# A change to a kernel

A Trainium2 kernel in raw Bass. Each change is traced through the code before it is run; then its result is given, and at the end why.

## The inputs

From the reference program:

~~~python
kernel_name = 'mk_adaln_d1_jaxref_r8_cde214'
_drawn_inputs = setup_inputs
def setup_inputs(seed: int=0):
    np.random.seed(seed)
    _w = jnp.asarray
    def _L0_attn_setup():
        import math
        import jax, jax.numpy as jnp
        import numpy as np
        N_HEADS = 16
        D_EMBED = 128
        key = jax.random.key(seed)
        ks = jax.random.split(key, 5)
        b, l, d = (2, 256, D_EMBED)
        return {'x': jax.random.normal(ks[0], (b, l, d), dtype=jnp.float32), 'w_in': jax.random.normal(ks[1], (3 * d, d), dtype=jnp.float32) * 0.02, 'b_in': jax.random.normal(ks[2], (3 * d,), dtype=jnp.float32) * 0.02, 'w_out': jax.random.normal(ks[3], (d, d), dtype=jnp.float32) * 0.02, 'b_out': jax.random.normal(ks[4], (d,), dtype=jnp.float32) * 0.02}
    _L0_attn_in = _L0_attn_setup()
    def _L0_ffn_setup():
        import jax, jax.numpy as jnp
        import numpy as np
        B, S, D, E, F = (2, 256, 128, 14, 256)
        key = jax.random.key(seed)
        k = jax.random.split(key, 4)
        h = jax.random.normal(k[0], (B, S, D), dtype=jnp.float32)
        router_w = jax.random.normal(k[1], (D, E), dtype=jnp.float32) * 0.02
        w1 = jax.random.uniform(k[2], (E, D, F), dtype=jnp.float32, minval=-1.0, maxval=1.0) * float(np.sqrt(6.0 / D))
        w2 = jax.random.uniform(k[3], (E, F, D), dtype=jnp.float32, minval=-1.0, maxval=1.0) * float(np.sqrt(6.0 / F))
        b1 = jnp.zeros((E, F), dtype=jnp.float32)
        b2 = jnp.zeros((E, D), dtype=jnp.float32)
        return {'h': h, 'router_w': router_w, 'w1': w1, 'b1': b1, 'w2': w2, 'b2': b2}
    _L0_ffn_in = _L0_ffn_setup()
    _L0_c = _w((lambda *s: np.random.randn(*s).astype(np.float32) * 0.05)(32, 128))
    _L0_wmod = _w((lambda *s: np.random.randn(*s).astype(np.float32) * 0.05)(128, 6 * 128) * 128 ** (-0.5))
    _d = {'L0_attn_x': _L0_attn_in['x'], 'L0_attn_w_in': _L0_attn_in['w_in'], 'L0_attn_b_in': _L0_attn_in['b_in'], 'L0_attn_w_out': _L0_attn_in['w_out'], 'L0_attn_b_out': _L0_attn_in['b_out'], 'L0_ffn_router_w': _L0_ffn_in['router_w'], 'L0_ffn_w1': _L0_ffn_in['w1'], 'L0_ffn_b1': _L0_ffn_in['b1'], 'L0_ffn_w2': _L0_ffn_in['w2'], 'L0_ffn_b2': _L0_ffn_in['b2'], 'L0_c': _L0_c, 'L0_wmod': _L0_wmod}
    _x0 = _d['L0_attn_x']
    _d['L0_attn_x'] = jax.random.normal(jax.random.fold_in(jax.random.key(seed), 1), (32, 256, 128), dtype=_x0.dtype)
    del _x0
    return _d
def setup_inputs(seed=0):
    import zlib
    import numpy as np
    out = dict(_drawn_inputs(seed))
    spreads = {'L0_ffn_b1': (0.0, 2.0), 'L0_ffn_b2': (0.0, 2.0)}
    factors = {'L0_attn_w_in': 4.175, 'L0_attn_b_in': 8.0, 'L0_attn_w_out': 4.152, 'L0_attn_b_out': 8.0}
    for name, (base, spread) in spreads.items():
        noise = np.random.default_rng([zlib.crc32(name.encode()), seed]).standard_normal(out[name].shape)
        drawn = base * np.exp(spread * noise) if base else spread * noise
        out[name] = jnp.asarray(drawn.astype(out[name].dtype))
    for name, factor in factors.items():
        out[name] = (out[name] * factor).astype(out[name].dtype)
    return out
~~~

## The kernel

This version passes the check below. Parts that the changes do not touch are left out, as marked.

~~~python
from contextlib import ExitStack
import concourse.bass as bass
from concourse import mybir
from concourse.alu_op_type import AluOpType as ALU
F32 = mybir.dt.float32
BF16 = mybir.dt.bfloat16
I32 = mybir.dt.int32
ACT = mybir.ActivationFunctionType
AX_X = mybir.AxisListType.X
ds = bass.ds
P = 128
D = 128
B = 32
L = 256
LT = L // P
T = B * LT
# ... lines 17 to 23 left out
EPS = 1e-5
# ... lines 25 to 34 left out
H2, X2, GW, ID = 0, D, 2 * D, 3 * D
ROW = 3 * D + 1
OUT = D + 1
SLOTS = 16
READ = 4
MORE = 5
ROOMS = SLOTS + MORE
NT = T + E - 1
TURNS = NT // SLOTS
WHOLE = T - (E - 1)
SHARED = NT - WHOLE
# ... lines 46 to 52 stand in the diff
PRIMED = 4
FIRST = 2
LATE = 3
ACT_FIRST = 8
AT_W1, AT_W2, AT_OUT = 2, 4, 5
MAP_TURNED = 8
# ... lines 59 to 68 left out
MODROWS = 4
MOD_GA, MOD_SCALE, MOD_SHIFT, MOD_GB = range(MODROWS)
# ... lines 71 to 75 left out
class Steps:
    def __init__(self, eng, sem, held):
        self.eng, self.sem, self.held, self.n = eng, sem, held, 0
    def then(self, ins):
        self.after(self.did(ins))
    def did(self, ins):
        self.n += 1
        ins.then_inc(self.sem, 1)
        return self.n
    def after(self, n, plain=False):
        self.eng.wait_ge(self.sem, n)
        if plain:
            self.plain()
    def plain(self):
        self.eng.sem_inc(self.held, 1)
class Batch:
    def __init__(self, n):
        self.n = n
    def there(self):
        return 0 <= self.n < B
    def ago(self, j):
        return Batch(self.n - j)
    def slot(self, ring):
        return self.n % ring
    def earlier(self, ring):
        return self.n // ring
    def done(self, ahead=0):
        return min(self.n + 1 + ahead, B)
class Group:
# ... lines 105 to 108 left out
    def at(self, b):
        first = self.tiles.start + LT * self.batches.index(b)
        return slice(first, first + LT)
def group_of(b):
    return Group(b // 2 if b < 2 * PAIRED else b - PAIRED)
PAIRED = 14
GROUPS = B - PAIRED
RING_MOD = 8
RING_ROWS = 6
# ... lines 118 to 128 left out
def over_batches(iteration, drain):
    for k in range(B):
        iteration(Batch(k))
# ... lines 132 to 137 left out
def visits():
    whole_ones, shared_ones = iter(range(WHOLE)), iter(range(SHARED))
    between = WHOLE - FIRST_SHARED + PACKED
# ... lines 141 to 146 left out
VISITS = visits()
AT_VISIT = [q for q, (f, v) in enumerate(VISITS) if f is not None]
def whole_of(q):
    return VISITS[q][0] if 0 <= q < NT else None
def shared_of_visit(q):
# ... lines 152 to 158 stand in the diff
def by_act(q):
    v = shared_of_visit(q)
    return q < ACT_FIRST or (v is not None and v % 2 == 1)
def fetched(q):
    return sum(1 for k in range(q + 1) if not by_act(k)), sum(1 for k in range(q + 1) if by_act(k))
def merged_by(k):
    return min(k + E, 2 * k + 2)
def stores():
    order, packed = [], 0
    for q in range(NT):
        f, v = VISITS[q]
        if f is not None:
            order.append((f, None))
        while packed < PACKED and v is not None and merged_by(packed) == v + 1:
# ... lines 173 to 177 left out
def early_slots(b):
    first = EARLY_STEP * (b.n - EARLY_AT)
    return range(first, first + EARLY_STEP) if 0 <= first < EARLY else ()
def build_adaln_attention_moe(nc, x, w_qkv, b_qk, b_v, w_out, b_out, router_w, w1x, w2, b2, c_t, wmod,
                              ident, before, expert_row, first_row, tile_numbers, token_numbers, out):
    with ExitStack() as ctx:
        def sb(name, shape, dt=F32):
            return ctx.enter_context(nc.sbuf_tensor(name, shape, dt))
        def ps(name, shape, dt=F32):
            return ctx.enter_context(nc.psum_tensor(name, shape, dt))
        def sem(name):
            return ctx.enter_context(nc.semaphore(name))
# ... lines 190 to 193 left out
        early_dram = dram("early_dram", (2, EARLY), I32)
        parts_dram = dram("parts_dram", (2, 2, 3, P, L), BF16)
        table = dram("table", (PAD_AT + ROOM, ROW))
# ... lines 197 to 228 left out
        pad_tile = sb("pad_tile", [P, ROW])
        x_s = sb("x_s", [P, T, D])
        more_rooms = sb("more_rooms", [P, MORE, ROW])
        q_stack = [sb(f"q_stack{p}", [P, HALF, L], BF16) for p in range(2)]
        k_stack = [sb(f"k_stack{p}", [P, HALF, L], BF16) for p in range(2)]
        bn1 = sb("bn1", [P, LT, 6])
# ... lines 235 to 240 stand in the diff
        qk = sb("qk", [P, 2, L])
        rest = sb("rest", [P, 2, L])
        parts = sb("parts", [P, 2, 2, 3, L], BF16)
        neg_max = sb("neg_max", [P, 2, LT * H])
        exp_sum = sb("exp_sum", [P, 2, LT * H])
# ... lines 246 to 248 left out
        mod_b = [sb(f"mod_b{r}", [P, MODROWS, D]) for r in range(RING_MOD)]
        w_gated = sb("w_gated", [P, D])
        opt_t = sb("opt_t", [P, L])
        h_scaled = sb("h_scaled", [P, LT, D])
        h2_t = sb("h2_t", [P, L])
        rows = [sb(f"rows{r}", [P, LT, ROW]) for r in range(RING_ROWS)]
# ... lines 255 to 262 left out
        weight = [sb(f"weight{r}", [P, 2 * LT]) for r in range(2)]
        place = sb("place", [P, 2, 2 * LT, E])
        place_i = [sb(f"place_i{r}", [P, 2 * LT], I32) for r in range(RING_ROWS)]
# ... lines 266 to 294 left out
        early_k = sb("early_k", [EARLY, 2, E])
        early_col = sb("early_col", [EARLY, 4])
        early_out = sb("early_out", [EARLY, 2], I32)
# ... lines 298 to 302 left out
        rows_in = [x_room[:, s * ROW:s * ROW + ROW] for s in range(SLOTS)]
# ... lines 304 to 306 left out
        after_rows = SLOTS * ROW
# ... lines 308 to 325 left out
        map_out = [side_a[0:1, n * NT:n * NT + WHOLE - EARLY] for n in range(2)]
# ... lines 327 to 354 left out
        mod_b_loaded = [sem(f"mod_b_loaded{r}") for r in range(RING_MOD)]
# ... lines 356 to 358 left out
        pool_steps = sem("pool_steps")
# ... lines 360 to 362 left out
        stats = sem("stats")
        rstd_ready = sem("rstd_ready")
# ... lines 365 to 388 left out
        x2_ready = sem("x2_ready")
        xhat2_ready = sem("xhat2_ready")
        h2_ready = sem("h2_ready")
# ... lines 392 to 399 left out
        counted = sem("counted")
        placed = sem("placed")
        weighed = sem("weighed")
        weighted = sem("weighted")
        scattered = [sem(f"scattered{r}") for r in range(RING_ROWS)]
# ... lines 405 to 410 stand in the diff
        merged = sem("merged")
        packed_stored = sem("packed_stored")
        rows_loaded = [sem(f"rows_loaded{s}") for s in range(SLOTS)]
        x_turned = sem("x_turned")
        x_t_ready = sem("x_t_ready")
# ... lines 416 to 430 left out
        def load_many(eng, row, at, n, low, high):
            return nc.values_load_multi_w_load_instructions(
                row[0:1, ds(at, n)], (eng.engine,), min_val=low, max_val=high,
                skip_runtime_bounds_check_because="counts and experts are bounded by the shapes")[1]
        def split_by(eng, steps, b):
            eng.wait_ge(qk_ready, b.done())
# ... lines 437 to 439 left out
            p = b.slot(2)
            steps.plain()
            steps.then(eng.tensor_copy(parts[:, p, :, 0, :], qk[:, :, :]))
            steps.then(eng.tensor_tensor(rest[:, :, :], qk[:, :, :], parts[:, p, :, 0, :], ALU.subtract))
            steps.plain()
# ... lines 445 to 453 left out
        def _(sp):
# ... lines 455 to 463 left out
            sp.dma_start(b_out_s[:, :], b_out.broadcast_to([B, D])).then_inc(w_in_loaded, 16)
            sp.dma_start(router_s[:, :], router_w).then_inc(w_in_loaded, 16)
            load_x(2)
            def store_parts(b):
                p = b.slot(2)
                sp.wait_ge(parts_ready, b.done())
                sp.dma_start(parts_dram[p].rearrange("q s r t -> r (q s) t"),
                             parts[:, p].rearrange("r q s t -> r (q s) t")).then_inc(parts_stored, 16)
            def parts_landed(b):
                sp.wait_ge(parts_stored, 16 * b.n + 16)
                steps.plain()
            def pad_front(n):
                first, end = PADS[n]
                sp.dma_start(table.rearrange("(e r) c -> r e c", r=ROOM)[0:P, first:end, :],
                             pad_tile[:, :].rearrange("p (o c) -> p o c", o=1).broadcast_to([P, end - first, ROW])).then_inc(pad_stored, 16)
# ... lines 479 to 484 left out
            steps.plain()
            load_stacks_by(sp, 0, (0,))
            store_parts(Batch(1))
            parts_landed(Batch(1))
            load_stacks_by(sp, 1, (0, 1))
            load_x(3)
            def load_late(b):
# ... lines 492 to 494 left out
                if 0 <= k < E // 2:
                    e = slice(2 * k, 2 * k + 2)
                    if kind == 0:
                        sp.dma_start(w1x_s[:, e, :], w1x[:, e, :]).then_inc(w_moe_loaded, 16)
                        sp.dma_start(b2_s[:, e, :], b2[:, 2 * k * D:(2 * k + 2) * D].broadcast_to([P, 2 * D])).then_inc(w_moe_loaded, 16)
                    else:
                        sp.dma_start(w2_s[:, e, :, :], w2[:, e, :, :]).then_inc(w_moe_loaded, 16)
            def load_mod(b):
                r = b.slot(RING_MOD)
                sp.dma_start(mod_b[r][:, :, :], mod_rows[ds(b.n, 1), :].broadcast_to([P, MODROWS * D])).then_inc(mod_b_loaded[r], 16)
            early_rows = []
            def load_early(b):
                if b.n == EARLY_AT:
                    sp.wait_ge(early_known, 32)
# ... lines 509 to 515 stand in the diff
                if early_slots(b):
                    load_early(b)
                if b.n == EARLY_AT - 2:
                    sp.wait_ge(early_set, 1)
                    for c in range(2):
                        sp.dma_start(early_dram[c:c + 1, :].rearrange("c k -> k c"), early_out[:, c:c + 1]).then_inc(early_stored, 16)
                if b.n == EARLY_AT - 1:
                    sp.wait_ge(early_stored, 32)
                    sp.dma_start(expert_now[0:1, 0:EARLY], early_dram[0:1, :]).then_inc(early_known, 16)
                    sp.dma_start(tile_row[0:1, 0:EARLY], early_dram[1:2, :]).then_inc(early_known, 16)
# ... lines 526 to 541 left out
                if b.ago(-2).there():
                    parts_landed(b.ago(-2))
                    sp.wait_ge(scored, PAIRS * b.n + PAIRS)
                    load_stacks_by(sp, b.slot(2), (0, 1))
            whole_rows, shared_rows, ends = [None] * EARLY, [], []
            def read_rows():
# ... lines 548 to 553 left out
                whole_rows.extend(load_many(sp, tile_row, EARLY, whole_reload(EARLY), 0, PAD_AT))
# ... lines 555 to 557 left out
            for r in range(RING_ROWS):
                sp.wait_ge(scattered[r], 16 * LT * len(range(r, B, RING_ROWS)))
            def load(j, s, turn):
# ... lines 561 to 564 left out
                if whole_reload(j) and j > EARLY:
# ... lines 566 to 568 left out
                if whole_of(j - ROOMS) is not None:
# ... lines 570 to 574 left out
                row = whole_rows[f] if v is None else shared_rows[v]
# ... lines 576 to 579 left out
            over_tiles(load, EARLY, 0)
            for s in range(SLOTS):
                sp.wait_ge(out_stored[s], 16 * len(range(s, WHOLE, SLOTS)))
            sp.wait_ge(packed_stored, 16 * PACKED)
        @block.gpsimd
        def _(pool):
# ... lines 586 to 588 left out
            pool.memset(eps_s[:, :], EPS).then_inc(consts_set, 1)
# ... lines 590 to 594 left out
            def mod_row(b, r):
                return mod_b[b.slot(RING_MOD)][:, r:r + 1, :].broadcast_to([P, LT, D])
            def root(count):
                pool.wait_ge(stats, count)
                var = mv[:, :, :, 1:2].rearrange("p k t o -> p (k t o)")
                steps.then(pool.tensor_tensor(rstd[:, 0, :], var, eps_s[:, :], ALU.add))
                pool.tensor_tensor(rstd[:, 1, :], rstd[:, 0, :], minus_half[:, :], ALU.pow).then_inc(rstd_ready, 1)
            def per_row(v):
                return v.rearrange("p (t o) -> p t o", o=1).broadcast_to([P, LT, D])
            def normalise_x(b):
                pool.wait_ge(rstd_ready, b.n + 1)
                steps.plain()
                for t in range(LT):
                    last = pool.tensor_scalar(xhat1[b.slot(2)][:, t, :], x_s[:, LT * b.n + t, :], mv[:, 0, t, 0:1], rstd[:, 1, t:t + 1],
                                              ALU.subtract, ALU.mult)
                last.then_inc(xhat1_ready, 1)
            def normalise_x2(b):
                pool.wait_ge(rstd_ready, b.n + 6)
                steps.plain()
                for t in range(LT):
                    last = pool.tensor_scalar(xhat2[:, t, :], rows[b.slot(RING_ROWS)][:, t, X2:X2 + D], mv[:, 1, t, 0:1],
                                              rstd[:, 1, LT + t:LT + t + 1], ALU.subtract, ALU.mult)
                last.then_inc(xhat2_ready, 1)
            def attention_rows(b):
                pool.wait_ge(inverted, b.done())
                need(pool, att_turned, b.n)
                def each_head(v):
                    return v.rearrange("p (n o) -> p n o", o=1).broadcast_to([P, LT * H, DH])
                pool.tensor_tensor(att[:, :, :].rearrange("p t (h d) -> p (t h) d", d=DH), each_head(exp_sum[:, b.slot(2), :]),
                                   each_head(inverse[:, :]), ALU.mult).then_inc(att_ready, 1)
            def gate(b):
                pool.wait_ge(mod_b_loaded[b.slot(RING_MOD)], 16 * b.earlier(RING_MOD) + 16)
                need(pool, projected, b.n)
                pool.tensor_tensor(w_gated[:, :], w_out_s[:, :], mod_b[b.slot(RING_MOD)][:, MOD_GA, :], ALU.mult).then_inc(gated, 1)
            def modulate2(b):
                pool.wait_ge(xhat2_ready, b.done())
                steps.then(pool.tensor_tensor(h_scaled[:, :, :], xhat2[:, :, :], mod_row(b, MOD_SCALE), ALU.mult))
                pool.tensor_tensor(rows[b.slot(RING_ROWS)][:, :, H2:H2 + D], h_scaled[:, :, :], mod_row(b, MOD_SHIFT),
                                   ALU.add).then_inc(h2_ready, 1)
            def number_rows(b):
                steps.then(pool.tensor_scalar(rows[b.slot(RING_ROWS)][:, :, ID:ROW].bitcast(I32),
                                              token_id[:, :].rearrange("p (t o) -> p t o", o=1), L * b.n + L, None, ALU.add))
            def weigh_rows(b):
                g = group_of(b.n)
                r, at = b.slot(RING_ROWS), g.at(b.n)
                pool.wait_ge(weighed, g.n + 1)
                if b.n < B - 2:
                    number_rows(b)
                pool.tensor_tensor(rows[r][:, :, GW:GW + D], mod_row(b, MOD_GB), per_row(weight[g.n % 2][:, at]),
                                   ALU.mult).then_inc(weighted, 1)
            def scatter(b, tiles):
                g = group_of(b.n)
                r, at = b.slot(RING_ROWS), g.at(b.n)
# ... lines 648 to 654 stand in the diff
                                            rows[r][:, t, :], None).then_inc(scattered[r], 16)
            root(1)
            root(2)
            normalise_x(Batch(1))
            root(3)
            normalise_x(Batch(2))
            split_by(pool, steps, Batch(1))
            pool.wait_ge(w_in_loaded, 16 * LOADS_IN)
            def iteration(b):
                if b.ago(1).there():
                    attention_rows(b.ago(1))
                root(b.n + 4)
# ... lines 667 to 673 left out
                for n in leaving(b):
                    if n >= 0:
                        weigh_rows(Batch(n))
# ... lines 677 to 680 left out
                for s in early_slots(b):
                    pool.wait_ge(rows_loaded[s], 16)
                for n in leaving(b):
                    if n >= 0:
                        scatter(Batch(n), range(1) if n == B - LATE - 1 else range(LT))
# ... lines 686 to 703 stand in the diff
            def store(n):
                q = AT_VISIT[n]
                pool.wait_ge(out_ready, q + 1)
                need(pool, out_stored[n % SLOTS], 16 * (n // SLOTS))
                room = rows_in[q % ROOMS]
                pool.indirect_dma_start(out_rows, bass.IndirectOffsetOnAxis(ap=room[:, ID:ROW].bitcast(I32), axis=0),
                                        room[:, GW:GW + D], None).then_inc(out_stored[n % SLOTS], 16)
# ... lines 711 to 715 left out
            for n, k in STORES[FIRST:]:
                if n is not None:
# ... lines 718 to 721 left out
        def _(act):
# ... lines 723 to 728 left out
            def exp_pair(b, i):
                act.wait_ge(maxed, PAIRS * b.n + i + 1)
                p, buf = b.slot(2), scores[:, (PAIRS * b.n + i) % RING, :]
# ... lines 732 to 737 left out
            def take_att(b):
                act.wait_ge(att_turned, b.done())
# ... lines 740 to 765 left out
            def drain():
                last = Batch(B - 1)
                router_exp(group_of(B - 3))
# ... lines 769 to 782 left out
                router_exp(group_of(B - 2))
# ... lines 784 to 787 left out
                router_exp(group_of(B - 1))
# ... lines 789 to 802 left out
            act.dma_start(expert_s[:, :, :], expert_row.broadcast_to([P, 3 * E])).then_inc(w_in_loaded, 16)
            act.dma_start(tile_no[:, :], tile_numbers).then_inc(w_in_loaded, 16)
            act.dma_start(shared_no[:, 0:2], tile_numbers[WHOLE - EARLY:NT - EARLY, :]).then_inc(w_in_loaded, 16)
            act.dma_start(token_id[:, :], token_numbers).then_inc(w_in_loaded, 16)
            act.dma_start(next_row[:, :], first_row.broadcast_to([P, E])).then_inc(w_in_loaded, 16)
# ... lines 808 to 825 left out
        def _(pe):
# ... lines 827 to 837 left out
            def turn_x(b):
                pe.wait_ge(xhat1_ready, b.done())
# ... lines 840 to 844 left out
            def project_q(b):
                pe.wait_ge(h_ready, b.done())
# ... lines 847 to 850 left out
            def project_k(b):
                pe.matmul(side_b[:, L:2 * L], w_qk_s[:, 1, :], h_t[b.slot(RING_H)][:, :], start=True, stop=True).then_inc(qk_done, 1)
            def score(b, i):
# ... lines 854 to 858 left out
                for j in range(2):
                    for e in range(2):
                        r = slice(64 * e, 64 * e + 64)
                        at = e * 512 + j * L
# ... lines 863 to 865 left out
            def turn_att(b):
                pe.wait_ge(att_ready, b.done())
                pe.wait_ge(h_ready, b.done(3))
# ... lines 869 to 873 left out
            def project_v(b):
                pe.wait_ge(att_t_ready, b.done())
                pe.matmul(v_p, w_qkv_s[:, 2, :], h_t[b.slot(RING_H)][:, :], start=True, stop=True).then_inc(v_done, 1)
            def project_out(b):
                pe.wait_ge(opt_t_ready, b.done())
                pe.wait_ge(gated, b.done())
# ... lines 880 to 886 left out
            def turn_h2(b):
                pe.wait_ge(h2_ready, b.done())
                pe.wait_ge(qk_ready, b.done(4))
# ... lines 890 to 894 left out
            def route(b):
                pe.wait_ge(h2_t_ready, b.done())
                need(pe, logits_taken, b.n)
                for t in range(LT):
                    last = pe.matmul(logit_p[:, t * E:t * E + E], h2_t[:, t * P:t * P + P], router_s[:, :], start=True, stop=True)
                last.then_inc(logits_done, 1)
            def rank(g, taken):
                pe.wait_ge(hot_ready, g.n + 1)
                pe.wait_ge(logits_taken, taken)
                need(pe, counted, g.n)
                def blocks(v, low, high):
                    return v[:, low:high, :].rearrange("p t e -> p (t e)")
                low, total = g.tiles.start, 2 * LT
                pe.matmul(blocks(rank_p, low, total + 1), before_s[:, :], blocks(one_hot, low, total + 1),
                          start=True, stop=False, skip_group_check=True)
                for k in range(1, total - low + 1):
                    last = pe.matmul(blocks(rank_p, low + k, total + 1), ones_s[:, :], blocks(one_hot, low, total + 1 - k),
                                     start=False, stop=(k == total - low), skip_group_check=True)
                last.then_inc(ranked, 1)
# ... lines 914 to 921 left out
            turn_x(Batch(1))
            project_q(Batch(1))
            project_k(Batch(1))
# ... lines 925 to 927 left out
            def iteration(b):
                score(b, 0)
                if placing(b):
                    rank(placing(b), b.n - 2)
# ... lines 932 to 935 left out
                if whole(b):
                    rank(whole(b), b.n - 2)
# ... lines 938 to 953 left out
                if b.ago(2).there():
                    route(b.ago(2))
            whole_experts, shared_experts = [], []
            def load_experts(at, n):
                (whole_experts if at < WHOLE else shared_experts).extend(load_many(pe, expert_now, at, n, 0, E - 1))
            def expert_of(q):
                f, v = VISITS[q]
                return whole_experts[f] if v is None else shared_experts[v]
            def turn_map():
                pe.wait_ge(map_set, 2)
                for n, column in enumerate((0, 2)):
                    last = pe.matmul(map_out[n], map_f[0:WHOLE - EARLY, column:column + 1], ident_s[0:WHOLE - EARLY, 0:WHOLE - EARLY],
# ... lines 966 to 972 left out
            def turn_tile(j):
# ... lines 974 to 976 left out
                pe.transpose(turned[j % 2], rows_in[j % ROOMS][:, H2:H2 + D], ident_s[:, :]).then_inc(x_turned, 1)
# ... lines 978 to 994 left out
            def tile(j, s, turn):
                if j == MAP_TURNED:
                    turn_map()
                if j == EARLY:
# ... lines 999 to 1018 left out
            def drain():
                last = Batch(B - 1)
                project_out(last.ago(1))
                rank(group_of(B - 3), B - 2)
# ... lines 1023 to 1028 left out
                keep_busy(0, 1)
                turn_att(last)
                pe.wait_ge(early_known, 32)
                pe.wait_ge(w_moe_loaded, 16 * LOADS_MOE)
                expand(0)
                keep_busy(0, 1)
# ... lines 1035 to 1048 stand in the diff
                expand(2)
                route(last)
                expand(3)
                load_experts(PRIMED, EARLY - PRIMED)
                rank(group_of(B - 1), B)
            over_batches(iteration, drain)
            over_tiles(tile, PRIMED, AT_W2)
        @block.vector
        def _(dve):
            steps = Steps(dve, dve_steps, dve_held)
            dve.memset(mv[:, :, :, :], 1.0)
# ... lines 1060 to 1066 left out
            def sums_of_rows(src, bn, key):
                for t in range(LT):
                    last = dve.bn_stats(bn[:, t, :], src(t))
                step[key] = steps.did(last)
            def x_row(b, t):
                return x_s[:, ds(LT * b.n + t, 1), :].rearrange("p t d -> p (t d)")
            def x2_row(b, t):
                return rows[b.slot(RING_ROWS)][:, t, X2:X2 + D]
# ... lines 1075 to 1079 left out
            def stats_x2(b):
                dve.wait_ge(x2_ready, b.done())
                steps.plain()
                sums_of_rows(lambda t: x2_row(b, t), bn2, "rows")
            def means(of_x, of_rows, taken=0):
                if of_x:
                    need(dve, xhat1_ready, taken)
                    steps.after(step["x"], plain=True)
                    for t in range(LT):
                        last = dve.bn_aggr(mv[:, 0, t, :], bn1[:, t, :])
                if of_rows:
                    steps.after(step["rows"], plain=True)
                    for t in range(LT):
                        last = dve.bn_aggr(mv[:, 1, t, :], bn2[:, t, :])
                last.then_inc(stats, 1)
            def scale_h2(b, count):
                dve.wait_ge(stats, count)
                steps.plain()
                dve.wait_ge(h2_ready, b.n)
                for t in range(LT):
# ... lines 1100 to 1111 stand in the diff
                dve.wait_ge(xhat1_turned, b.done())
                dve.tensor_scalar(h_t[b.slot(RING_H)][:, :], xhat_p, scale_a[:, ds(b.n, 1)], shift_a[:, ds(b.n, 1)],
                                  ALU.mult, ALU.add).then_inc(h_ready, 1)
            def take_qk(b):
                dve.wait_ge(qk_done, b.done())
                need(dve, parts_ready, b.n)
                dve.tensor_tensor(qk[:, :, :], side_b[:, :].rearrange("p (s t) -> p s t", s=2),
                                  b_qk_s[:, 1, :].rearrange("p (s o) -> p s o", o=1).broadcast_to([P, 2, L]), ALU.add).then_inc(qk_ready, 1)
            def row_max(b, i):
                dve.wait_ge(scored, PAIRS * b.n + i + 1)
                t, g = i // 4, i % 4 * 2
                to = neg_max[:, b.slot(2), t * H:t * H + H].rearrange("p (e g) -> p e g", e=2)[:, :, g:g + 2]
                dve.tensor_reduce(to, scores[:, (PAIRS * b.n + i) % RING, :].rearrange("p (e j m) -> p e j m", e=2, j=2),
                                  AX_X, ALU.max, negate=True).then_inc(maxed, 1)
            def invert_sums(b):
                dve.wait_ge(exped, PAIRS * b.n + PAIRS)
                need(dve, att_ready, b.n)
                dve.reciprocal(inverse[:, :], exp_sum[:, b.slot(2), :]).then_inc(inverted, 1)
            def take_att(b):
                dve.wait_ge(att_turned, b.done())
                dve.tensor_copy(att_t[:, :], att_p).then_inc(att_t_ready, 1)
            def weigh_values(b):
                dve.wait_ge(v_done, b.done())
                dve.scalar_tensor_tensor(out=opt_t[:, :], in0=v_p, scalar=b_v_s[:, 0:1], in1=att_t[:, :],
                                         op0=ALU.add, op1=ALU.mult).then_inc(opt_t_ready, 1)
            def take_h2(b):
                dve.wait_ge(h2_turned, b.done())
                need(dve, logits_done, b.n)
                dve.tensor_copy(h2_t[:, :], h2_turn).then_inc(h2_t_ready, 1)
            def residual(b):
                dve.wait_ge(projected, b.done())
                r = b.slot(RING_ROWS)
                need(dve, scattered[r], 16 * LT * b.earlier(RING_ROWS))
                dve.tensor_tensor(rows[r][:, :, X2:X2 + D], x2_p.rearrange("p (t d) -> p t d", t=LT),
                                  x_s[:, ds(LT * b.n, LT), :], ALU.add).then_inc(x2_ready, 1)
            def bcast(v):
                return v.rearrange("p (t o) -> p t o", o=1).broadcast_to([P, v.shape[1], E])
            def per_tile(g, v):
                return v.rearrange("p (o e) -> p o e", o=1).broadcast_to([P, LT * len(g.batches), E])
            logits = logit_p.rearrange("p (t e) -> p t e", t=LT)
            def take_logits(b):
                dve.wait_ge(logits_done, b.done())
                dve.tensor_copy(logit_s[:, group_of(b.n).at(b.n), :], logits).then_inc(logits_taken, 1)
            def highest(g):
                dve.wait_ge(logits_taken, g.batches[-1] + 1)
                step["top"] = steps.did(dve.tensor_reduce(top[:, g.tiles], logit_s[:, g.tiles, :], AX_X, ALU.max))
            def compare(g):
                steps.after(step["top"])
# ... lines 1160 to 1162 left out
            def compare_last(b):
                g = group_of(b.n)
                dve.wait_ge(logits_done, b.done())
# ... lines 1166 to 1170 left out
            def candidates(g):
                dve.wait_ge(below_ready, g.n + 1)
                step["first"] = steps.did(dve.scalar_tensor_tensor(out=first[:, g.tiles, :], in0=below[:, g.tiles, :], scalar=0.0,
                                                    in1=per_tile(g, expert_s[:, 0, :]), op0=ALU.is_ge, op1=ALU.mult))
            def choose(g):
                steps.after(step["first"])
                step["rank"] = steps.did(dve.tensor_reduce(rank_top[:, g.tiles], first[:, g.tiles, :], AX_X, ALU.max))
            def mark(g):
                steps.after(step["rank"])
                need(dve, ranked, g.n)
                dve.tensor_tensor(one_hot[:, g.tiles, :], first[:, g.tiles, :], bcast(rank_top[:, g.tiles]), ALU.is_equal).then_inc(hot_ready, 1)
            def find_place(g):
                dve.wait_ge(ranked, g.n + 1)
                step["place"] = steps.did(dve.tensor_tensor(place[:, 0, g.tiles, :], rank_p[:, g.tiles, :],
                                                            per_tile(g, next_row[:, :]), ALU.add))
            def count_rows(g):
                steps.after(step["place"])
                dve.tensor_tensor(next_row[:, :], next_row[:, :], rank_p[:, 2 * LT, :], ALU.add).then_inc(counted, 1)
# ... lines 1189 to 1191 left out
            def own_place(g):
                step["own"] = steps.did(dve.tensor_tensor(place[:, 1, g.tiles, :], place[:, 0, g.tiles, :], one_hot[:, g.tiles, :], ALU.mult))
            def note_place(g):
                steps.after(step["own"])
                dve.tensor_reduce(place_i[g.n % RING_ROWS][:, g.tiles], place[:, 1, g.tiles, :], AX_X, ALU.max).then_inc(placed, 1)
            def weigh(g):
                dve.wait_ge(expl_ready, g.n + 1)
                step["weight"] = steps.did(dve.tensor_reduce(weight_sum[:, g.tiles], exp_l[:, g.tiles, :], AX_X, ALU.add))
            def invert_weight(g):
# ... lines 1201 to 1206 stand in the diff
            dve.tensor_copy(ident_qk[:, :].rearrange("p (e d g) -> p e d g", e=2, d=DH),
                            ident_s[:, :].rearrange("p (e g d) -> p e d g", e=2, g=HALF)).then_inc(weights_scaled, 1)
            for n in range(2):
                dve.tensor_scalar(w_qk_s[:, n, :].rearrange("p (e d g) -> p e d g", e=2, d=DH),
                                  w_qkv_s[:, n, :].rearrange("p (e g d) -> p e d g", e=2, g=HALF),
                                  (SCALE, 1.0)[n], None, ALU.mult).then_inc(weights_scaled, 1)
# ... lines 1213 to 1215 left out
            dve.wait_ge(rstd_ready, 1)
            for t, done in enumerate((centred, xhat1_ready)):
                dve.tensor_scalar(xhat1[0][:, t, :], x_s[:, t, :], mv[:, 0, t, 0:1], rstd[:, 1, t:t + 1],
                                  ALU.subtract, ALU.mult).then_inc(done, 1)
            stats_x(Batch(1))
            dve.wait_ge(xhat1_ready, 1)
            steps.plain()
            means(True, False)
            make_h(Batch(0))
            dve.wait_ge(b_qk_turned, 1)
            steps.plain()
# ... lines 1227 to 1229 left out
            for side, done in enumerate((first_rest, qk_ready)):
                dve.wait_ge(first_high, side + 1)
                dve.scalar_tensor_tensor(out=rest[:, side, :], in0=first_qk[side], scalar=b_qk_s[:, 1, side:side + 1],
                                         in1=parts[:, 0, side, 0, :], op0=ALU.add, op1=ALU.subtract).then_inc(done, 1)
            for side, done in enumerate((first_q_ready, parts_ready)):
                dve.wait_ge(first_middle, side + 1)
                dve.tensor_tensor(parts[:, 0, side, 2, :], rest[:, side, :], parts[:, 0, side, 1, :], ALU.subtract).then_inc(done, 1)
            make_h(Batch(1))
            stats_x(Batch(2))
            dve.wait_ge(xhat1_ready, 2)
            steps.plain()
            means(True, False)
# ... lines 1242 to 1246 left out
            def modulate(n):
# ... lines 1248 to 1253 left out
                steps.then(dve.scalar_tensor_tensor(out=rows_out[:, (MOD_GA, MOD_GB)[n], :], in0=signed, scalar=2.0, in1=large,
# ... lines 1255 to 1267 left out
            take_qk(Batch(1))
            dve.wait_ge(mod_taken, 2)
            steps.plain()
# ... lines 1271 to 1274 left out
            steps.plain()
            dve.tensor_copy(before_s[:, :], before_f[:, :])
            dve.tensor_scalar(next_row[:, :], next_row[:, :], float(P), None, ALU.add)
            def prepare_below():
                e_row = expert_s[0:NT, 1, :]
                of_e = e_row.rearrange("p (e o) -> p e o", o=1).broadcast_to([NT, E, E])
                than_e = e_row.rearrange("p (o e) -> p o e", o=1).broadcast_to([NT, E, E])
# ... lines 1282 to 1284 left out
            def prepare_map():
                dve.tensor_scalar(shared_no[:, 2:3], shared_no[:, 1:2], -float(WHOLE - EARLY), None, ALU.add)
# ... lines 1287 to 1297 left out
            def early_counts():
                step["early"] = steps.did(dve.tensor_tensor(early_i[:, 0, :], next_row[0:NT, :], first_row_of[:, :], ALU.subtract))
            def early_shift():
                steps.after(step["early"])
                step["early"] = steps.did(dve.tensor_scalar(early_i[:, 1, :], early_i[:, 0, :], P.bit_length() - 1, None, ALU.arith_shift_right))
            def early_full():
                steps.after(step["early"])
                step["early"] = steps.did(dve.tensor_copy(n_full, early_i[:, 1, :]))
            def early_below():
                steps.after(step["early"])
                each = n_full.rearrange("p (o e) -> p o e", o=1).broadcast_to([NT, E, E])
                step["early"] = steps.did(dve.tensor_tensor(tiles_below[:, :, :], below_it[:, :, :], each, ALU.mult))
            def early_sums():
                steps.after(step["early"])
                step["early"] = steps.did(dve.tensor_reduce(n_below, tiles_below[:, :, :], AX_X, ALU.add))
            def early_reach():
                steps.after(step["early"])
                steps.then(dve.tensor_tensor(n_upto, n_below, n_full, ALU.add))
                k = tile_no[0:EARLY, 1:2].broadcast_to([EARLY, E])
                step["early"] = steps.did(dve.tensor_tensor(early_k[:, 0, :], k, early_f[0:EARLY, 2, :], ALU.is_ge))
# ... lines 1318 to 1338 left out
                step["done"] = steps.did(dve.scalar_tensor_tensor(out=sums_of[:, 3, :], in0=n_taken, scalar=float(P), in1=first_row_of[:, :],
                                                                  op0=ALU.mult, op1=ALU.add))
            def iteration(b):
                ahead, fresh = b.ago(-2), b.ago(-3)
                tail, norm = b.ago(1), b.ago(2)
                marked, placed_now, routed = marking(b), placing(b), whole(b)
# ... lines 1345 to 1479 left out
            def take_map():
                dve.wait_ge(map_turned, 1)
                dve.tensor_copy(expert_now[:, EARLY:WHOLE], map_out[0])
                dve.tensor_scalar(tile_row[:, EARLY:WHOLE], map_out[1], float(PAD_AT), None, ALU.add).then_inc(map_ready, 1)
# ... lines 1484 to 1521 left out
            def shared_bounds():
# ... lines 1523 to 1525 left out
                step["shared"] = steps.did(dve.tensor_tensor(bounds[:, 1, 1, :], bounds[:, 0, 1, :], starts[:, 0, 1, :], ALU.add))
            def shared_low():
                steps.after(step["shared"])
# ... lines 1529 to 1533 left out
                step["shared"] = steps.did(dve.tensor_copy(starts[:, 1, 0, :], sums_of[0:SHARED, 3, :]))
            def shared_high():
                steps.after(step["shared"])
                dve.tensor_tensor(shared_of[:, 1, :, :], starts[:, 1, :, :], shared_of[:, 3, :, :], ALU.subtract)
                dve.tensor_scalar(shared_of[:, 4, 0, :], upto_s, float(P), None, ALU.mult)
                step["shared"] = steps.did(dve.tensor_tensor(shared_of[:, 4, 1, :], shared_of[:, 3, 1, :], f_rest, ALU.add))
            def shared_in():
                steps.after(step["shared"])
                visit = shared_no[:, 1:2].rearrange("p (a o) -> p a o", o=1).broadcast_to([SHARED, 2, 2 * E])
                steps.then(dve.tensor_tensor(in_span[:, 0:2, :, :].rearrange("p k l e -> p k (l e)"), visit,
                                             bounds[:, :, :, :].rearrange("p k l e -> p k (l e)"), ALU.is_ge))
                step["shared"] = steps.did(dve.tensor_tensor(in_span[:, 2, :, :], in_span[:, 0, :, :], in_span[:, 1, :, :], ALU.subtract))
            def shared_columns():
                steps.after(step["shared"])
                here = in_span[:, 2:3, :, :].rearrange("p o l e -> p o (l e)").broadcast_to([SHARED, 6, 2 * E])
                steps.then(dve.tensor_tensor(shared_p[:, :, :], here, shared_of[:, :, :, :].rearrange("p k l e -> p k (l e)"), ALU.mult))
                step["shared"] = steps.did(dve.tensor_reduce(shared_f[:, 0, :], shared_p[:, :, :], AX_X, ALU.add))
            def shared_edges():
                steps.after(step["shared"])
# ... lines 1553 to 1560 left out
            def take_shared():
# ... lines 1562 to 1569 left out
                steps.plain()
# ... lines 1571 to 1578 left out
            def gate_y(n):
                dve.wait_ge(y_biased, n + 1)
                dve.tensor_tensor(y_gated_s[:, n % 2, :], y_biased_s[:, n % 2, :], rows_in[n % ROOMS][:, GW:GW + D],
                                  ALU.mult).then_inc(y_gated, 1)
            def out_y(n):
                room = rows_in[n % ROOMS]
                dve.wait_ge(y_gated, n + 1)
                dve.tensor_tensor(room[:, GW:GW + D], y_gated_s[:, n % 2, :], room[:, X2:X2 + D], ALU.add).then_inc(out_ready, 1)
            def merge(n):
# ... lines 1588 to 1591 left out
                dve.scalar_tensor_tensor(out=to, in0=room[:, GW:ROW].bitcast(I32), scalar=mine[:, v:v + 1], in1=to,
# ... lines 1593 to 1597 left out
            def tile(j, s, turn):
# ... lines 1599 to 1617 left out
                elif n > PRIMED:
# ... lines 1619 to 1624 left out
                    if shared_of_visit(n - 2) is not None:
# ... lines 1626 to 1630 left out
            def drain():
                last, norm = Batch(B - 1), Batch(B - 2)
                routed, one, other = group_of(B - 3), group_of(B - 2), group_of(B - 1)
                highest(routed)
                compare(routed)
                candidates(routed)
                choose(routed)
# ... lines 1638 to 1669 stand in the diff
                invert_weight(one)
                take_h2(last)
                compare_last(last)
                candidates(other)
                choose(other)
                mark(other)
                weigh(other)
                invert_weight(other)
                find_place(other)
                count_rows(other)
# ... lines 1680 to 1685 stand in the diff
                    gate_y(n)
                for n in range(FIRST):
                    out_y(n)
                map_counts()
                whole_y(FIRST)
                map_rows()
# ... lines 1692 to 1739 left out
~~~

## The check

Each version is built for the chip and then run in the instruction-level simulator with its race detector on. The run must end, and the outputs must be finite and agree with the reference within bounds. A version can fail by a data race, a semaphore race, a deadlock, NaN or inf, wrong values, a read of memory that it has not written, or a refusal by the build. The simulator fills memory that was never written with NaN and refuses most reads of bytes that still belong to an earlier tile.

## Change 1, to the kernel above

~~~diff
--- before.py
+++ after.py
@@ -46,7 +46,7 @@
 PACKED = T - WHOLE
 SHARED_COL = 52
 assert SHARED_COL >= WHOLE and SHARED_COL * 4 % 16 == 0 and SHARED_COL + SHARED <= (TURNS + 1) * SLOTS
-EARLY = 12
+EARLY = 14
 EARLY_AT = 24
 EARLY_STEP = 2
 MAP_AT = EARLY_AT - 7
@@ -152,7 +152,7 @@
     return VISITS[q][1] if 0 <= q < NT else None
 def whole_reload(q):
     f = whole_of(q)
-    return min(READ, WHOLE - f) if f is not None and f >= EARLY and (f - EARLY) % READ == 0 else 0
+    return min(READ - f % READ, WHOLE - f) if f is not None and (f == EARLY or (f > EARLY and f % READ == 0)) else 0
 def shared_reload(q):
     v = shared_of_visit(q)
     return min(READ, SHARED - v) if v is not None and v % READ == 0 else 0
@@ -235,6 +235,7 @@
         bn2 = sb("bn2", [P, LT, 6])
         mv = sb("mv", [P, 2, LT, 2])
         rstd = sb("rstd", [P, 2, 2 * LT])
+        root_x2 = sb("root_x2", [P, LT])
         xhat1 = [sb(f"xhat1_{p}", [P, LT, D]) for p in range(2)]
         xhat2 = sb("xhat2", [P, LT, D])
         h_t = [sb(f"h_t{r}", [P, L]) for r in range(RING_H)]
@@ -405,6 +406,7 @@
         early_set = sem("early_set")
         early_stored = sem("early_stored")
         early_known = sem("early_known")
+        last_weighted = sem("last_weighted")
         map_set = sem("map_set")
         map_turned = sem("map_turned")
         map_ready = sem("map_ready")
@@ -509,7 +511,7 @@
                     early_rows.extend(load_many(sp, tile_row, 0, EARLY, 0, PAD_AT))
                 for r in range(RING_ROWS):
                     sp.wait_ge(scattered[r], 16 * LT * len(range(r, b.n - 5, RING_ROWS)))
-                sp.wait_ge(x2_ready, -(-EARLY * ROW // (LT * D)))
+                sp.wait_ge(x2_ready, -(-(early_slots(b)[-1] + 1) * ROW // (LT * D)))
                 for s in early_slots(b):
                     sp.dma_start(rows_in[s][:, :], table[ds(early_rows[s], P), :]).then_inc(rows_loaded[s], 16)
             def iteration(b):
@@ -648,7 +650,10 @@
                 if b.n == 0:
                     pool.wait_ge(pad_stored, 16 * len(PADS))
                 pool.wait_ge(placed, g.n + 1)
-                pool.wait_ge(weighted, b.done())
+                if b.n < B - 1:
+                    pool.wait_ge(weighted, b.done())
+                else:
+                    pool.wait_ge(last_weighted, 1)
                 steps.plain()
                 for t in tiles:
                     pool.indirect_dma_start(table, bass.IndirectOffsetOnAxis(ap=place_i[g.n % RING_ROWS][:, at.start + t:at.start + t + 1], axis=0),
@@ -686,18 +691,14 @@
             def drain():
                 last = Batch(B - 1)
                 attention_rows(last)
-                root(B + 4)
                 gate(last)
                 scatter(last.ago(LATE), range(1, LT))
                 weigh_rows(last.ago(2))
-                scatter(last.ago(2), range(1))
-                root(B + 5)
-                scatter(last.ago(2), range(1, LT))
+                scatter(last.ago(2), range(LT))
                 number_rows(last.ago(1))
                 number_rows(last)
                 weigh_rows(last.ago(1))
                 scatter(last.ago(1), range(LT))
-                weigh_rows(last)
                 scatter(last, range(LT))
                 store(0)
                 store(1)
@@ -1035,14 +1036,14 @@
                 project_v(last)
                 turn_h2(last.ago(1))
                 keep_busy(0, 2)
+                route(last.ago(1))
                 project_out(last)
                 load_experts(0, PRIMED)
                 expand(1)
                 contract(0)
-                route(last.ago(1))
+                rank(group_of(B - 2), B - 1)
                 turn_tile(2)
                 contract(1)
-                rank(group_of(B - 2), B - 1)
                 turn_tile(3)
                 keep_busy(2, 2)
                 turn_h2(last)
@@ -1100,12 +1101,18 @@
                     step["scaled"] = steps.did(dve.scalar_tensor_tensor(
                         out=h_scaled[:, t, :], in0=x2_row(b, t), scalar=mv[:, 1, t, 0:1], in1=mod_b[b.slot(RING_MOD)][:, MOD_SCALE, :],
                         op0=ALU.subtract, op1=ALU.mult))
-            def shift_h2(b, count):
-                dve.wait_ge(rstd_ready, count)
+            def root_of_rows(b, count):
+                dve.wait_ge(stats, count)
+                steps.plain()
+                dve.wait_ge(h2_ready, b.n)
+                step["root"] = steps.did(dve.tensor_scalar(root_x2[:, :], mv[:, 1, :, 1:2].rearrange("p t o -> p (t o)"), EPS, 0.5,
+                                                           ALU.add, ALU.mult))
+            def shift_h2(b):
+                steps.after(step["root"])
                 steps.after(step["scaled"])
                 for t in range(LT):
                     last = dve.scalar_tensor_tensor(
-                        out=rows[b.slot(RING_ROWS)][:, t, H2:H2 + D], in0=h_scaled[:, t, :], scalar=rstd[:, 1, LT + t:LT + t + 1],
+                        out=rows[b.slot(RING_ROWS)][:, t, H2:H2 + D], in0=h_scaled[:, t, :], scalar=root_x2[:, t:t + 1],
                         in1=mod_b[b.slot(RING_MOD)][:, MOD_SHIFT, :], op0=ALU.mult, op1=ALU.add)
                 last.then_inc(h2_ready, 1)
             def make_h(b):
@@ -1201,6 +1208,15 @@
                 steps.after(step["weight"])
                 need(dve, weighted, Group(g.n - 1).batches[0])
                 dve.reciprocal(weight[g.n % 2][:, g.tiles], weight_sum[:, g.tiles]).then_inc(weighed, 1)
+            def weigh_last():
+                b = Batch(B - 1)
+                g = group_of(b.n)
+                r, at = b.slot(RING_ROWS), g.at(b.n)
+                dve.wait_ge(weighed, g.n + 1)
+                steps.plain()
+                dve.tensor_tensor(rows[r][:, :, GW:GW + D], mod_b[b.slot(RING_MOD)][:, MOD_GB:MOD_GB + 1, :].broadcast_to([P, LT, D]),
+                                  weight[g.n % 2][:, at].rearrange("p (t o) -> p t o", o=1).broadcast_to([P, LT, D]),
+                                  ALU.mult).then_inc(last_weighted, 1)
             stats_x(Batch(0))
             means(True, False)
             dve.wait_ge(w_qk_loaded, 16 * LOADS_QK)
@@ -1638,32 +1654,34 @@
                 mark(routed)
                 residual(norm)
                 invert_sums(last)
+                find_place(routed)
+                count_rows(routed)
                 stats_x2(norm)
                 means(False, True)
-                find_place(routed)
-                count_rows(routed)
+                scale_h2(norm, B + 4)
+                root_of_rows(norm, B + 4)
+                shift_h2(norm)
                 own_place(routed)
                 note_place(routed)
                 weigh(routed)
                 invert_weight(routed)
-                scale_h2(norm, B + 4)
-                shift_h2(norm, B + 4)
                 weigh_values(last)
                 take_h2(norm)
                 dve.wait_ge(early_known, 32)
                 dve.wait_ge(w_moe_loaded, 16 * LOADS_MOE)
                 load_experts(0, EARLY)
-                residual(last)
-                stats_x2(last)
-                means(False, True)
                 compare_last(norm)
                 candidates(one)
                 choose(one)
                 mark(one)
-                scale_h2(last, B + 5)
+                residual(last)
+                stats_x2(last)
+                means(False, True)
                 find_place(one)
                 count_rows(one)
-                shift_h2(last, B + 5)
+                scale_h2(last, B + 5)
+                root_of_rows(last, B + 5)
+                shift_h2(last)
                 own_place(one)
                 note_place(one)
                 weigh(one)
@@ -1680,6 +1698,7 @@
                 note_ends()
                 own_place(other)
                 note_place(other)
+                weigh_last()
                 for n in range(FIRST):
                     bias_y(n)
                 for n in range(FIRST):
~~~

### Trace

1. Hunks in order.
- `EARLY` 12 to 14: early slots, `early_k`/`early_col`/`early_out`, `map_out` width, `load_many` sizes.
- `whole_reload`: reload points realigned to multiples of `READ`.
- New SBUF `root_x2` `[P, 2]`; new semaphore `last_weighted`.
- `load_early`: the `x2_ready` threshold now depends on the slots loaded.
- `scatter`: batch 31 waits for `last_weighted`.
- Pool drain: `root(B + 4)`, `root(B + 5)` and `weigh_rows(last)` removed; the scatter of batch 29 joined.
- PE drain: `route(last.ago(1))` and `rank(group_of(B - 2), B - 1)` earlier.
- DVE: new `root_of_rows`; `shift_h2` reads `root_x2`; new `weigh_last`; drain reordered and calls it.

2. `EARLY`. `early_slots(b)` gives slots 0,1 at batch 24, 6,7 at 27 and 12,13 at 30. Does every slot still have a load? 14 slots need seven batches, 24 to 30, all below B = 32. Does the overlaid storage become free in time? For slots 0,1: 2·385/256 rounds up to 4 batches of `x2_ready`. For 6,7: 8·385/256 = 12.03, so 13. For 12,13: 14·385/256 = 21.05, so 22. Each threshold covers the columns up to the end of the last slot loaded, counted from the room's start, and 22 residuals are reachable at batch 30. The `x_room` declaration itself is among omitted lines.

3. Is the table data behind these slots stored before the read? SP waits, per ring, for `scattered` counts of `range(r, b.n - 5, RING_ROWS)`, so at batch 24 batches 0 to 18 have landed, and at batch 30 batches 0 to 24. Which batches feed the early choice stands in omitted lines. About 18 batches hold 36 tiles' worth of rows; at most 14 of the expert remainders are partial, leaving at least 22 whole ones, above 14.

4. `whole_reload`. WHOLE = 64 − 13 = 51. f = 14 gives min(4 − 2, 37) = 2, covering 14 and 15. f = 16 gives 4, f = 20 gives 4, and so on; f = 48 gives min(4, 3) = 3, covering 48 to 50. No whole tile after 13 is left without a register value and none is read beyond 50. The map width 37 is used by `map_out` through `WHOLE - EARLY` and by `take_map` through `EARLY:WHOLE`; they agree.

5. Removed Pool roots. Does any remaining wait need `rstd_ready` at 36 or above? Pool's roots at start give 3; `root(b.n + 4)` over 32 iterations waits `stats` up to 35 and brings `rstd_ready` to 35. `normalise_x2` waits `b.n + 6`; with batch 29 that is 35. The old `shift_h2` waits for 36 and 37 are gone with their producers. No printed wait is stranded.

6. Order around `mv` and `root_x2` on VectorE. `means(False, True)` raises `stats` to 36; `scale_h2(norm, B + 4)` and `root_of_rows(norm, B + 4)` both wait for 36, so the aggregates are complete. `shift_h2` waits `step["root"]` and `step["scaled"]`; the semaphore waits supply the order that the Trainium skill on the Vector engine requires for a same-engine read after write. For batch 31, `dve.wait_ge(h2_ready, b.n)` needs 31, which is batch 30's shift, the last reader of `root_x2` and `h_scaled`. That reuse is closed.

7. `weigh_last`. It writes `rows[1]` columns GW for batch 31. Were the old bytes already scattered? `residual(last)` earlier needs `scattered[1]` for five earlier batches (1, 7, 13, 19, 25), so yes. The weight read follows `dve.wait_ge(weighed, g.n + 1)`, i.e. 18, which `invert_weight(other)` reaches before on the same queue. Pool then waits `placed` 18 and `last_weighted` 1; row numbers of batch 31 were written by Pool itself through `steps.then`. `weighted` now ends at 31; scatter of batch 30 needs 31, and the weight reuse need concerns batch 30 at most. Closed.

8. PE order. Does the earlier `rank` deadlock? `route` of batch 30 needs `h2_t_ready` 31, which `take_h2(norm)` gives before DVE's `compare_last(norm)`. `rank` needs `hot_ready` 17 from `mark(one)`, which now precedes `residual(last)`; `mark(one)` does not need `project_out(last)`. `find_place(one)` needs that rank, and nothing that PE issues ahead of it in the printed lines needs `find_place(one)`. `turn_h2(last)` comes later and needs `shift_h2(last)`, which DVE reaches after `find_place(one)`. No cycle in the printed lines; the ScalarE drain is partly left out.

9. `root_of_rows` value. The removed path computed on Pool `rstd[:, 0, :]` = var + eps, then `ALU.pow` with `minus_half`, an inverse square root by name and use. The new line is `dve.tensor_scalar(root_x2[:, :], mv..., EPS, 0.5, ALU.add, ALU.mult)`. Does that give the same factor? It gives (var + 1e-5)·0.5. With variance 1 the old factor is 1.0 and the new 0.5; with 2 it is 0.707 against 1.0; they agree only near 2^(2/3) = 1.587. `scale_h2` only subtracts the mean and multiplies by MOD_SCALE, so nothing later restores the inverse root. `shift_h2` multiplies by this factor directly into `rows[...][:, t, H2:H2 + D]`.

10. Does the wrong factor reach the output? Batches 30 and 31, 512 of 8192 tokens, carry the wrong H2. `take_h2` and `route` form their router logits from it, so the weight 1/sum(exp) and possibly the chosen expert change, and the expert's input is scaled wrongly. x is standard normal per token, so the variance starts near 1 and the attention branch adds a gated amount; a factor near 0.5 is typical. The result stays finite and passes through GW into `out_y`. The gate's size is set in partly omitted `modulate` lines (`in0=signed, scalar=2.0, in1=large`), so the exact output error cannot be formed; a very small gate could hide it.

11. Operand legality: `root_x2` is fp32 SBUF `[P, 2]`, its input `mv[:, 1, :, 1:2]` is a two-element strided view in SBUF, and add and mult with immediates are plain VectorE arithmetic. `root_x2[:, t:t + 1]` is a `[P, 1]` pointer scalar. The build has no printed ground to refuse these.

12. Weighing: waits, slots and reload counts hold in the printed lines. The certain fault on every schedule is the arithmetic of step 9, a halved variance where an inverse square root belongs, for the last two batches. The forecast is finite but wrong values; the remaining doubt is how strongly the gate damps the expert branch against the bound.

Verdict before the run: it gives wrong values (chance of passing: 7 in 100).

### Result

The version failed with a data race.

~~~text
RaceCondition: Single-core race (core 0)
WRITE(rows1) without proper synchronization with prior op READ(rows1) that updates scattered1 to 144, but this WRITE only waited on scattered1 >= 128. The prior op is SDMA packets on SWDGE queue 0 (qPoolDynamic) engines 0,1,2,3,4,5,6,7,8,9,10,11,12,13,14,15 (#50 on engine 0).
Prior Instruction I-2910 :  PL DMACopy out=[dt.float32@table_set:[[385, 124800], [1, 385]]] in=[dt.float32@rows1_set:[[770, 128], [1, 385]], dt.int32@place_i0_set+2:[[4, 128], [1, 1]], R[Pool_last_index_2908]] queue=qPoolDynamic mode=Copy oob_is_err=True cce_op=AluOpType.bypass single_packet=False ant_dge_precooked=False  update:S[scattered1]+=16
Current Instruction I-2991 :  PL TensorScalarPtr wait:S[pool_steps]>=189 out=[dt.int32@rows1_set+384:[[770, 128], [385, 2]]] in=[dt.int32@token_id_set:[[2, 128], [1, 2]], 8192] op0=AluOpType.add reverse0=False op1=AluOpType.bypass reverse1=False apply_transpose=False is_tensor_scalar_addr=False is_scalar_tensor_tensor=False is_tensor_tensor_scan=False negate_second_output=False  update:S[pool_steps]++1
~~~

## Trying a fix

The message's write I-2991, immediate 8192 = 256·31 + 256, is Pool's `number_rows(last)`. Its prior read I-2910 is batch 25's first scatter from `rows1`, raising `scattered1` to 144; the write was ordered only after 128. Batches 1, 7, 13, 19 and 25 total 160. Deleted `root(B + 5)` waited for `stats` 37, raised after `residual(last)` had waited for 160. A repair must supply that order: `weigh_rows(last.ago(1))` waits for `weighed` 17, from `invert_weight(one)`, after `residual(last)`. Numbering batch 31 behind it needs no new wait. Batch 30's numbering already follows `weighed` 16, hence `residual(norm)`. Separately, step 9 found that `root_of_rows` halves variance plus EPS; it must raise it to the power -0.5, as `minus_half` and `ALU.pow` do on Pool.

~~~diff
--- before.py
+++ after.py
@@ -697,6 +697,6 @@
                 scatter(last.ago(2), range(LT))
                 number_rows(last.ago(1))
+                weigh_rows(last.ago(1))
                 number_rows(last)
-                weigh_rows(last.ago(1))
                 scatter(last.ago(1), range(LT))
                 scatter(last, range(LT))
@@ -1106,6 +1106,6 @@
                 steps.plain()
                 dve.wait_ge(h2_ready, b.n)
-                step["root"] = steps.did(dve.tensor_scalar(root_x2[:, :], mv[:, 1, :, 1:2].rearrange("p t o -> p (t o)"), EPS, 0.5,
-                                                           ALU.add, ALU.mult))
+                step["root"] = steps.did(dve.tensor_scalar(root_x2[:, :], mv[:, 1, :, 1:2].rearrange("p t o -> p (t o)"), EPS, -0.5,
+                                                           ALU.add, ALU.pow))
             def shift_h2(b):
                 steps.after(step["root"])
~~~

Pool's write for batch 31 now follows `weighed` 17 and through it all 160 of `scattered1`. `weighed` 17 does not depend on that write, so the move adds no cycle, and the row numbers still precede `scatter(last, ...)`. The two power factors become inverse roots. The remaining risks are whether VectorE accepts `ALU.pow` with an immediate, and a further race or deadlock in the reordered drain behind left-out lines. Chance of passing: 80 in 100.

The patched version was refused by the build.

~~~text
DOES NOT COMPILE: (TensorScalarPtr: I-12101)Source Kernel "kernel:"File "kernel.py",line 1108 [INTERNAL_ERROR] [NCC_IXCG864] ISA check failed
 6# 0x000055C3A9CFD59B in bin/walrus_driver
[cut]
~~~

### A second try, on top of the first

The refusal is the first try's own: its patch fell short, and nothing ran, so its account of the race is untested. The message names a TensorScalarPtr, I-12101, at line 1108, and "ISA check failed"; its tail is cut and names no operand. That is very likely the patched `dve.tensor_scalar` of `root_of_rows`, the only arithmetic that the try altered, with `ALU.pow` on VectorE. The printed power that builds is Pool's `tensor_tensor` in `root`. Add and mult cannot give an inverse root, so the lines that moved this root to VectorE are the fault. A repair has to take it from Pool again: `root(B + 4)` and `root(B + 5)`, with `shift_h2` waiting for `rstd_ready` 36 and 37. The rest of the change and the moved `number_rows(last)` stay.

~~~diff
--- before.py
+++ after.py
@@ -236,5 +236,4 @@
         mv = sb("mv", [P, 2, LT, 2])
         rstd = sb("rstd", [P, 2, 2 * LT])
-        root_x2 = sb("root_x2", [P, LT])
         xhat1 = [sb(f"xhat1_{p}", [P, LT, D]) for p in range(2)]
         xhat2 = sb("xhat2", [P, LT, D])
@@ -692,8 +691,10 @@
                 last = Batch(B - 1)
                 attention_rows(last)
+                root(B + 4)
                 gate(last)
                 scatter(last.ago(LATE), range(1, LT))
                 weigh_rows(last.ago(2))
                 scatter(last.ago(2), range(LT))
+                root(B + 5)
                 number_rows(last.ago(1))
                 weigh_rows(last.ago(1))
@@ -1102,16 +1103,10 @@
                         out=h_scaled[:, t, :], in0=x2_row(b, t), scalar=mv[:, 1, t, 0:1], in1=mod_b[b.slot(RING_MOD)][:, MOD_SCALE, :],
                         op0=ALU.subtract, op1=ALU.mult))
-            def root_of_rows(b, count):
-                dve.wait_ge(stats, count)
-                steps.plain()
-                dve.wait_ge(h2_ready, b.n)
-                step["root"] = steps.did(dve.tensor_scalar(root_x2[:, :], mv[:, 1, :, 1:2].rearrange("p t o -> p (t o)"), EPS, -0.5,
-                                                           ALU.add, ALU.pow))
-            def shift_h2(b):
-                steps.after(step["root"])
+            def shift_h2(b, count):
+                dve.wait_ge(rstd_ready, count)
                 steps.after(step["scaled"])
                 for t in range(LT):
                     last = dve.scalar_tensor_tensor(
-                        out=rows[b.slot(RING_ROWS)][:, t, H2:H2 + D], in0=h_scaled[:, t, :], scalar=root_x2[:, t:t + 1],
+                        out=rows[b.slot(RING_ROWS)][:, t, H2:H2 + D], in0=h_scaled[:, t, :], scalar=rstd[:, 1, LT + t:LT + t + 1],
                         in1=mod_b[b.slot(RING_MOD)][:, MOD_SHIFT, :], op0=ALU.mult, op1=ALU.add)
                 last.then_inc(h2_ready, 1)
@@ -1660,6 +1655,5 @@
                 means(False, True)
                 scale_h2(norm, B + 4)
-                root_of_rows(norm, B + 4)
-                shift_h2(norm)
+                shift_h2(norm, B + 4)
                 own_place(routed)
                 note_place(routed)
@@ -1681,6 +1675,5 @@
                 count_rows(one)
                 scale_h2(last, B + 5)
-                root_of_rows(last, B + 5)
-                shift_h2(last)
+                shift_h2(last, B + 5)
                 own_place(one)
                 note_place(one)
~~~

Pool again computes an operation that already builds. `root(B + 4)` needs only `stats` 36, and `weighed` 16 comes after `shift_h2(norm, B + 4)`, so no cycle forms. `root(B + 5)` follows `gate(last)`, which `residual(last)` needs through PE, and precedes the wait for `weighed` 17. Its `stats` 37 also covers the 160 of `scattered1`. What remains is a fault in the other reordered lines or `weigh_last`, with parts of the drains left out. Chance of passing: 85 in 100.

The patched version passed the check.

The passing run confirms the patched version as a whole; it was not run on a chip. It cures the race and the wrong factor, but orders more than needed: with `root(B + 5)` back, moving `number_rows(last)` is redundant, and no run tested that move alone. It gives up the root's move to VectorE. "A repair has to take it from Pool again" is false: VectorE's reciprocal and a `Sqrt` ACTIVATE also give an inverse root.

## Why change 1 failed

The rule, from the message and the Trainium skill's page on DMA: a Pool write over bytes that an indirect DMA reads must be ordered after those reads, here by that DMA's completion count, waited for directly or through another engine's wait. Before the change Pool inherited it through `root(B + 5)`; the `rows_loaded` waits imply less.

The second fault is arithmetic: the shift needs 1/sqrt(var + EPS). The build refused the try that put `ALU.pow` into VectorE's `tensor_scalar`, while Pool's `tensor_tensor` with `ALU.pow` builds.

A chip is exposed to the race too: issue order promises no completion, so batch 25's row could take batch 31's number. That DMA was issued much earlier, so a hit is unlikely; not run.

The trace in hindsight. Step 5 asked only whether a wait was left without its producer, and ended "No printed wait is stranded". It never asked what `pool.wait_ge(stats, count)` had ordered for Pool's later writes. Step 7 used `residual(last)` to cover the VectorE write of GW, correctly, then passed over Pool's with "row numbers of batch 31 were written by Pool itself through `steps.then`". That orders Pool against itself, not against batch 25's DMA. Listing Pool's waits before `number_rows(last)` would have shown none that follows `residual(last)`.

Step 9's finding holds by arithmetic. The race stopped the run first, so its effect on the output was not seen; the patched version lacks it, since its `shift_h2` reads `rstd` again. Step 12 ranked that fault alone, and its claim that the waits "hold in the printed lines" is false. Step 3's "About 18 batches" is an estimate: 19 batches, 0 to 18, have landed at batch 24, and which of them feed the early choice is not printed.

To carry over. When a compute step moves to another engine and its wait is deleted, list every later write on the old engine into a reused slot, and check that some remaining wait still implies that the DMA that last read that slot has finished its reads. Check too that the new engine has the operation the step needs.
